# A change to a kernel

A Trainium2 kernel in raw Bass. Each change is traced through the code before it is run; then its result is given, and at the end why.

## The inputs

From the reference program:

~~~python
kernel_name = 'mk_gnn_preln_d4_gnn_r16_1c521f'
~~~

The reference program's inputs, by name, type and shape:

~~~text
x: float32 [3125, 256]
src: int32 [103125]
dst: int32 [103125]
edge_attr_18: float32 [103125, 18]
edge_attr_64: float32 [103125, 64]
edge_type_8: int32 [103125]
edge_weight: float32 [103125]
L0_gnn_Wqkv: float32 [256, 512]
L0_gnn_bqkv: float32 [512]
L0_gnn_Wk_rpe: float32 [18, 128]
L0_gnn_bk_rpe: float32 [128]
L0_gnn_Wq_rpe: float32 [18, 128]
L0_gnn_bq_rpe: float32 [128]
L1_gnn_Wq: float32 [256, 256]
L1_gnn_bq: float32 [256]
L1_gnn_Wk: float32 [256, 256]
L1_gnn_bk: float32 [256]
L1_gnn_Wv: float32 [256, 256]
L1_gnn_bv: float32 [256]
L1_gnn_We: float32 [64, 32]
L1_gnn_be: float32 [32]
L1_gnn_Wo: float32 [256, 256]
L1_gnn_bo: float32 [256]
L1_gnn_ln1_g: float32 [256]
L1_gnn_ln1_b: float32 [256]
L1_gnn_ln2_g: float32 [256]
L1_gnn_ln2_b: float32 [256]
L1_gnn_W1: float32 [256, 1024]
L1_gnn_b1: float32 [1024]
L1_gnn_W2: float32 [1024, 256]
L1_gnn_b2: float32 [256]
L1_gnn_alpha: float32 [1]
L1_gnn_beta: float32 [1]
L2_gnn_weight: float32 [8, 256, 256]
L2_gnn_gamma: float32 [256]
L2_gnn_beta: float32 [256]
L3_gnn_W: float32 [256, 256]
L3_gnn_attn_l: float32 [4, 64]
L3_gnn_attn_r: float32 [4, 64]
L3_gnn_bias: float32 [256]
~~~

## The kernel

This version passes the check below. Parts that the changes do not touch are left out, as marked.

~~~python
from contextlib import ExitStack, contextmanager
import concourse.bass as bass
from concourse import mybir
F32 = mybir.dt.float32
BF16 = mybir.dt.bfloat16
I32 = mybir.dt.int32
ALU = mybir.AluOpType
ACT = mybir.ActivationFunctionType
AX_X = mybir.AxisListType.X
P = 128
N, DIM, E = 3125, 256, 103125
BN = P - 2
# ... lines 13 to 15 left out
G = 8
# ... lines 17 to 22 left out
PAIRS = G // 2
BUFS, BUFS2 = 4, 6
BLANK_LO = 200.0
BLANK_SEG = 4000.0
EP = T * P
# ... lines 28 to 32 left out
BIG = 1e30
DEN_EPS = 1e-16
GROUP = 5
MOST_HEADS = 16
GROUPS = NB // GROUP
# ... lines 38 to 45 left out
        self.kind, self.heads, self.order = kind, heads, order
        self.q_width, self.koff = q_width, koff
# ... lines 48 to 50 left out
def phase(nc, label):
    sems = []
    with ExitStack() as ctx:
# ... lines 54 to 58 left out
            def sem(name):
                s = nc.alloc_semaphore(f"{label}_{name}")
                sems.append(s)
                return s
            @staticmethod
            def block():
                return nc.Block()
        yield Ph
        nc.clear_and_free_semaphores(sems)
        nc.all_engine_barrier()
# ... lines 69 to 77 stand in the diff
        with ph.block() as block:
            @block.gpsimd
            def _(pool):
                n = [0]
# ... lines 82 to 85 left out
                for ident in (C.ident, C.ident_b):
                    link(pool.memset(ident[:], 0.0))
                    link(pool.affine_select(out=ident[:], in_=ident[:], compare_op=ALU.not_equal, fill=1.0,
# ... lines 89 to 118 left out
def sort_all(nc, C, A, x, by_src, by_dst, projected, kv0, q0):
    ps = C.psum
# ... lines 121 to 129 left out
    QW = q0.shape[2]
    QSCALE = 8 ** -0.5
    def at(j, b):
        return lambda k, o: j * (ROUND * k) + (b * k + o)
# ... lines 134 to 150 left out
    with phase(nc, "sort") as ph:
# ... lines 152 to 158 left out
        for i, K in enumerate(keys_of):
# ... lines 160 to 183 left out
        earlier = ph.sbuf("earlier", [P, 2, P], BF16)
# ... lines 185 to 312 left out
        with ph.block() as block:
# ... lines 314 to 351 left out
            def _(pe):
                pe.matmul(ps[0:NB, 0, 0:P], C.zeros_b[:, 0:NB], C.zeros_b[:], start=True, stop=False,
                          skip_group_check=True)
                def count(ready, r, steps_in):
# ... lines 356 to 366 left out
                pe.matmul(ps[0:NB, 0, 0:P], C.zeros_b[:, 0:NB], C.zeros_b[:], start=False, stop=True,
                          skip_group_check=True).then_inc(sums, 1)
                lay_out_sums(pe, 0)
        def scatter(K, attr_dram, words, beside):
            O, A_, rec = K.order, K.order.attrs, K.rec
# ... lines 372 to 390 left out
            with ph.block() as block:
# ... lines 392 to 464 left out
                def _(dve):
# ... lines 466 to 476 left out
                    def body(j, b, ahead, tail):
                        n, u = at(j, b), b % 2
                        for h in range(2):
                            dve.wait_ge(keys_ready, n(2, h + 1))
                            for c in range(4 * h, 4 * h + 4):
                                first, mates = (0, P) if c % 2 else (1, 0)
# ... lines 483 to 551 left out
        class FirstPass:
# ... lines 553 to 577 left out
            def count(pe, u, tiles):
# ... lines 579 to 609 left out
            def tensor_end(cls, pe):
# ... lines 611 to 613 left out
                pe.matmul(ps[0:NB, TABLE, P:2 * P], C.zeros_b[:, 0:NB], C.zeros_b[:], start=False, stop=True,
                          skip_group_check=True).then_inc(sums, 1)
# ... lines 616 to 670 left out
        class SecondPass:
# ... lines 672 to 685 left out
            def vector(dve, j, b, tail):
# ... lines 687 to 702 left out
                if b == 3:
                    dve.wait_ge(qkv_done, j + 1)
                    dve.wait_ge(kv_stored, j * 16)
                    dve.scalar_tensor_tensor(out=q0[:, bass.ds(j, 1), :].rearrange("p o w -> p (o w)"), in0=ps[:, SPARE, 0:QW], scalar=QSCALE,
                                             in1=qkv_b[:, 0:QW], op0=ALU.mult, op1=ALU.add).then_inc(qkv_staged, 1)
                    dve.tensor_tensor(kv_row[:], ps[:, SPARE, QW:QW + KV], qkv_b[:, QW:QW + KV], ALU.add).then_inc(qkv_staged, 1)
# ... lines 709 to 739 left out
            def scalar(act, j, b, d, tail):
# ... lines 741 to 749 left out
                if b == 2 and d == 1:
                    act.wait_ge(cur_turned, j + 1)
                    act.copy(cur_t[:], ps[:, SPARE, 0:2 * P].rearrange("p (k e) -> p k e", k=2)).then_inc(cur_copied, 1)
# ... lines 753 to 760 left out
        with ph.block() as block:
            @block.sync
            def _(sp):
                with nc.allow_non_contiguous_dma(reason="one word per tile"):
                    for i, K in enumerate(keys_of):
                        O = K.order
# ... lines 767 to 794 left out
def make_constants(nc, ctx):
    def sb(name, shape, dt=F32):
        return ctx.enter_context(nc.sbuf_tensor(name, shape, dt))
    C = Consts()
    C.psum = ctx.enter_context(nc.psum_tensor("banks", [P, 8, 512], F32))
    C.ident, C.ident_b = sb("ident", [P, P]), sb("ident_b", [P, P], BF16)
    C.lower, C.upper = sb("lower", [P, P]), sb("upper", [P, P])
    C.ones, C.to_next = sb("ones", [P, P]), sb("to_next", [P, P])
    C.zeros_b = sb("zeros_b", [P, P], BF16)
    C.iota, C.iota_i, C.iota_b = sb("iota", [P, P]), sb("iota_i", [P, P], I32), sb("iota_b", [P, P], BF16)
    C.columns, C.minus_p = sb("columns", [P, 2, P]), sb("minus_p", [P, 1])
    C.far_blank = sb("far_blank", [P, DIM + 2 * MOST_HEADS])
    C.far_blanked = nc.alloc_semaphore("far_blanked")
    return C
def make_order(nc, ctx, label, attrs, width, **words):
    def sb(name, shape, dt=F32):
        return ctx.enter_context(nc.sbuf_tensor(f"{label}_{name}", shape, dt))
    O = Order(label, attrs, width, **words)
    O.rec = nc.dram_tensor(f"{label}_records", (EP, width), F32, kind="Internal").ap()
    O.has_edges = sb("has_edges", [P, NB])
    O.duo_block = sb("duo_block", [1, STEPS], I32)
    O.cont_key, O.cont_all = sb("cont_key", [P, TB]), sb("cont_all", [P, TB * P])
    O.blank = sb("blank", [P, G, width])
    O.blanked = nc.alloc_semaphore(f"{label}_blanked")
    return O
def blocks_of(eng, O, j, b, bufs):
    word = eng.value_load(O.duo_block[0:1, bass.ds(j * bufs + b, 1)])
    return [((word >> (5 * m)) & 31).with_bounds(min_val=0, max_val=NB - 1) for m in range(PAIRS)]
def edge_layer(nc, C, L, label, tab, q, acc, weights):
    kind, H, O, koff = L.kind, L.heads, L.order, L.koff
    MW, OW, ps = L.msg_width, L.out_width, C.psum
    word0 = 0 if kind < 3 else O.attrs
    RW = O.width - word0
    seg, lo, idx = (O.words[w] - word0 for w in ("seg", "lo", "idx"))
# ... lines 829 to 839 stand in the diff
    HELD = 4
    ROUNDS = -(-STEPS // UNROLL)
    FINAL = STEPS - (ROUNDS - 1) * UNROLL
    def at(j, b):
        return lambda k, o: j * (UNROLL * k) + (b * k + o)
    def size(j):
        return FINAL if isinstance(j, int) and j == ROUNDS - 1 else UNROLL
    def first_steps(j, b, n):
        return isinstance(j, int) and j * UNROLL + b < n
# ... lines 849 to 852 left out
    def after(j, b, lead):
        if b + lead < size(j):
            return j, b + lead
        return None if isinstance(j, int) and j == ROUNDS - 1 else (j + 1, b + lead - UNROLL)
# ... lines 857 to 867 left out
    def lagging(j, b, lag):
        if b < size(j):
            return before(j, b, lag)
        return (j, b - lag) if b - lag < FINAL else None
    with phase(nc, label) as ph:
        rec = ph.sbuf("rec", [P, UNROLL, G, RW])
        reci = rec[:].bitcast(I32)
        kv = ph.sbuf("kv", [P, BUFS, G, koff + OW])
        hot = ph.sbuf("hot", [P, 2, G, P])
        hot_t = ph.sbuf("hot_t", [P, 2, G, P], HOT)
# ... lines 878 to 882 left out
        seg_wide = ph.sbuf("seg_wide", [P, G, H])
        pen = ph.sbuf("pen", [HG, 3, P + 1])
        run_max = ph.sbuf("run_max", [HG, P])
        seg_max = ph.sbuf("seg_max", [HG, P])
        last_max = ph.sbuf("last_max", [HG, P])
        below = ph.sbuf("below", [HG, P])
        expo = ph.sbuf("expo", [HG, P])
        score = ph.sbuf("score", [P, G, H])
        score_raw = ph.sbuf("score_raw", [P, G, H])
        pair_sums = ph.sbuf("pair_sums", [P, HELD, PAIRS, OW])
        if kind == 0:
            K = G // 2 * O.width
            w_attr = ph.sbuf("w_attr", [K, 2, 2 * QW])
            attr_t = ph.sbuf("attr_t", [K, 2, 2, P])
# ... lines 897 to 902 left out
        rec_in = [ph.sem(f"rec_in{i}") for i in range(UNROLL // LOAD)]
        gathered = [[ph.sem(f"gathered{b}{h}") for h in range(2)] for b in range(BUFS)]
        gathers_begun = ph.sem("gathers_begun")
        cols_ready = ph.sem("cols_ready")
        lo_rows = ph.sem("lo_rows")
        lo_apart = ph.sem("lo_apart")
# ... lines 909 to 914 stand in the diff
        score_turned = ph.sem("score_turned")
        below_done = ph.sem("below_done")
        max_kept = ph.sem("max_kept")
        exp_done = ph.sem("exp_done")
        exp_turned = ph.sem("exp_turned")
        tail_copied = ph.sem("tail_copied")
# ... lines 921 to 926 left out
        sums_copied = ph.sem("sums_copied")
        ends_out = ph.sem("ends_out")
        added = ph.sem("added")
        acc_kept = ph.sem("acc_kept")
        dve_set = ph.sem("dve_set")
# ... lines 932 to 938 stand in the diff
                if kind == 0:
                    sp.wait_ge(cleared, 1)
                    for c in range(G // 2):
                        for i, (w, bias) in enumerate(weights):
                            r0 = c * O.width
                            cols = slice(i * QW, i * QW + QW)
                            sp.dma_start(w_attr[r0:r0 + O.attrs, c % 2, cols], w).then_inc(weights_in, 16)
                            r0 += O.words["one"]
                            sp.dma_start(w_attr[r0:r0 + 1, c % 2, cols], bias.rearrange("(o n) -> o n", o=1)).then_inc(weights_in, 16)
                records = O.rec.rearrange("(t p) w -> p t w", p=P)
                def body(j, b):
# ... lines 950 to 952 left out
                    if not first_steps(j, b, UNROLL):
                        sp.wait_ge(score_done, at(j, b)(1, some) - UNROLL)
                    sp.dma_start(rec[:, b:b + some].rearrange("p s c w -> p (s c) w"),
                                 records[:, bass.ds(j * (UNROLL * G) + b * G, some * G), word0:O.width]).then_inc(rec_in[b // LOAD], 16)
                steps(sp, body)
            @block.gpsimd
            def _(pool):
                if kind == 0:
                    pool.memset(w_attr[:], 0.0).then_inc(cleared, 1)
                def body(j, b):
                    r = b % BUFS
                    pool.wait_ge(rec_in[b // LOAD], j * 16 + 16)
                    for c in range(G):
                        if c % 4 == 0:
                            if not first_steps(j, b, BUFS):
                                pool.wait_ge(summed, at(j, b)(PAIRS, c // 2 + 2) - BUFS * PAIRS)
# ... lines 969 to 974 left out
            def _(pe):
# ... lines 976 to 979 left out
                def spread_lo(j, b, h):
# ... lines 981 to 985 left out
                    elif not first_steps(j, b, 1):
                        pe.wait_ge(lo_apart, n(2, h) - 1)
                    for c in range(4):
                        last = pe.matmul(ps[:, LO_BANKS[h], P * c:P * c + P], lo_b[:, 4 * h + c:4 * h + c + 1].to_broadcast([P, P]),
                                         C.ident_b[:], start=True, stop=True)
                    last.then_inc(lo_rows, 1)
                def front(j, b):
                    n = at(j, b)
# ... lines 994 to 1011 stand in the diff
                    if kind == 3:
                        pe.wait_ge(hot_t_ready, n(2, 2))
                        pe.wait_ge(edges_used, n(1, 0))
                        for c in range(G):
                            last = pe.matmul(ps[:, 1, 3 * H * c:3 * H * c + 3 * H], hot_t[:, b % 2, c, :],
# ... lines 1017 to 1051 stand in the diff
                    pe.wait_ge(max_kept, n(1, 1))
                    ahead = after(j, b, 2)
                    if ahead and kind == 1:
# ... lines 1055 to 1069 stand in the diff
                            last = pe.matmul(ps[:, 6 + m % 2, 0:OW], hot[:, b % 2, c, :], kv[:, b % BUFS, c, koff:koff + OW],
                                             start=(c % 2 == 0), stop=(kind != 1 and c % 2 == 1))
                        if kind != 1:
                            last.then_inc(summed, 1)
                def with_past(j, b, m):
                    n = at(j, b)
                    block = blocks_of(pe, O, j, b, UNROLL)[m]
                    if not (first_steps(j, b, 1) and m == 0):
                        pe.wait_ge(acc_kept, n(PAIRS, m))
# ... lines 1079 to 1088 stand in the diff
                    ahead, beyond = (after(j, b, 1), after(j, b, 2)) if inside else (None, None)
                    if inside:
                        expand(j, b, (2,))
                    if older:
# ... lines 1093 to 1097 left out
                    if inside:
# ... lines 1099 to 1111 left out
                    if ahead:
                        expand(*ahead, (1,))
                    if beyond:
                        front(*beyond)
                    if oldest and kind == 1:
                        with_past(*oldest, 3)
                def body_by_halves(j, b):
# ... lines 1119 to 1128 stand in the diff
                        spread_lo(*ahead, 1)
# ... lines 1130 to 1136 stand in the diff
                        front(*beyond)
                def body_by_heads(j, b):
                    inside = b < size(j)
                    older, oldest = lagging(j, b, 1), lagging(j, b, 2)
                    ahead, beyond = (after(j, b, 1), after(j, b, 2)) if inside else (None, None)
# ... lines 1142 to 1162 left out
            def _(act):
                ends_rows = C.ends[0:T, 0:OW].rearrange("(i q) w -> q i w", q=2)
                def columns(j, b):
                    act.wait_ge(rec_in[b // LOAD], j * 16 + 16)
                    act.copy(lo_b[:], rec[:, b, :, lo])
                    act.copy(seg_wide[:], rec[:, b, :, seg:seg + 1].to_broadcast([P, G, H])).then_inc(cols_ready, 1)
                def part(j, b, h):
                    act.wait_ge(lo_rows, at(j, b)(2, h + 1))
                    act.activation(apart[:, 4 * h:4 * h + 4, :], ps[:, LO_BANKS[h], :].rearrange("p (c e) -> p c e", c=4), ACT.Abs,
                                   bias=C.minus_p[:]).then_inc(lo_apart, 1)
                def hot_rows(j, b, h):
                    n = at(j, b)
                    if not first_steps(j, b, 2):
                        act.wait_ge(at_edges, n(DU, 0) - DU)
                    act.wait_ge(lo_apart, n(2, h + 1))
                    act.activation(hot_t[:, b % 2, 4 * h:4 * h + 4, :], apart[:, 4 * h:4 * h + 4, :], ACT.Relu, bias=1.0, scale=-1.0
                                   ).then_inc(hot_t_ready, 1)
# ... lines 1180 to 1193 stand in the diff
                    for c in range(G):
                        last = act.activation(off[:, c, :], C.columns[:, c % 2, :], ACT.Abs, bias=column[:, b % 2, c:c + 1], scale=-1.0)
                    last.then_inc(off_ready, 1)
                    if between:
                        move_sums(*between, (2,))
                    if not first_steps(j, b, 2):
                        act.wait_ge(summed, n(PAIRS, 0) - PAIRS)
                    act.wait_ge(off_ready, n(1, 1))
                    act.activation(hot[:, b % 2], off[:], ACT.Relu, bias=1.0, scale=-1.0).then_inc(hot_ready, 1)
                def exponentials(j, b):
                    act.wait_ge(below_done, at(j, b)(1, 1))
# ... lines 1205 to 1210 stand in the diff
                    n = at(j, b)
                    if 0 in pairs and b % HELD == 0:
                        act.wait_ge(ends_out, j * (UNROLL // HELD * 16) + b // HELD * 16)
                    blocks = blocks_of(act, O, j, b, UNROLL) if kind == 1 else None
                    for m in pairs:
                        act.wait_ge(summed, n(PAIRS, m + 1))
                        if kind == 1:
                            act.copy(acc[:, bass.ds(blocks[m], 1), :].rearrange("p o w -> p (o w)"), ps[:, 6 + m % 2, 0:OW]
                                     ).then_inc(acc_kept, 1)
                            act.copy(pair_sums[ENDS:P, b % HELD, m, :], ps[ENDS:P, 6 + m % 2, 0:OW]).then_inc(sums_copied, 1)
                            continue
                        if not first_steps(j, b, 1):
                            act.wait_ge(added, n(PAIRS, m) - (PAIRS - 1))
                        act.copy(pair_sums[:, b % HELD, m, :], ps[:, 6 + m % 2, 0:OW]).then_inc(sums_copied, 1)
                    if PAIRS - 1 in pairs and (b % HELD == HELD - 1 or b == size(j) - 1):
                        held = b % HELD + 1
                        act.wait_ge(sums_copied, n(PAIRS, PAIRS))
                        act.dma_start(ends_rows[:, bass.ds(at(j, b + 1 - held)(PAIRS, 0), held * PAIRS), :],
                                      pair_sums[BN:P, 0:held].rearrange("p s m w -> p (s m) w")).then_inc(ends_out, 16)
                act.wait_ge(dve_set, 2)
                columns(0, 0)
# ... lines 1232 to 1237 stand in the diff
                def body(j, b):
                    inside = b < size(j)
                    older, oldest = lagging(j, b, 1), lagging(j, b, 2)
                    ahead, beyond = (after(j, b, 1), after(j, b, 2)) if inside else (None, None)
# ... lines 1242 to 1249 left out
                    if older:
                        exponentials(*older)
                    if oldest:
# ... lines 1253 to 1258 stand in the diff
                    if older and kind < 3:
                        tails(*older)
                    if older:
# ... lines 1262 to 1272 left out
            def _(dve):
                dve.memset(acc[:], 0.0).then_inc(dve_set, 1)
                dve.memset(pen[:], -BIG).then_inc(dve_set, 1)
# ... lines 1276 to 1287 left out
                def tie(j, b):
                    n = at(j, b)
                    dve.tensor_tensor(tied[:], rec[:, b, :, seg], O.cont_all[:, bass.ds(n(G, 0), G)], ALU.is_equal).then_inc(placed, 1)
                def place(j, b):
                    n = at(j, b)
                    if not first_steps(j, b, 2):
                        dve.wait_ge(off_ready, n(1, 0) - 1)
                    dve.wait_ge(placed, n(2, 1))
                    dve.scalar_tensor_tensor(out=column[:, b % 2, :], in0=tied[:], scalar=float(BN), in1=rec[:, b, :, lo],
                                             op0=ALU.mult, op1=ALU.max).then_inc(placed, 1)
                def scan(j, b, beside):
                    n = at(j, b)
# ... lines 1300 to 1306 stand in the diff
                    dve.wait_ge(scanned, n(2, 1))
                    dve.tensor_tensor_scan(seg_max[:, ::-1], behind[:, 1:P + 1][:, ::-1], run_max[:, ::-1], -BIG,
                                           ALU.add, ALU.max).then_inc(scanned, 1)
# ... lines 1310 to 1312 left out
                    dve.wait_ge(exp_turned, n(1, 0))
                    dve.tensor_tensor(below[:], sc_t, seg_max[:], ALU.subtract).then_inc(below_done, 1)
                    dve.scalar_tensor_tensor(out=last_max[:], in0=behind[:, 1:P + 1], scalar=0.0, in1=seg_max[:],
                                             op0=ALU.is_lt, op1=ALU.mult).then_inc(max_kept, 1)
                def add_sums(j, b, blocks, m):
                    n = at(j, b)
                    dve.wait_ge(sums_copied, n(PAIRS, m + 1))
                    if not (first_steps(j, b, 1) and m == 0):
                        dve.wait_ge(added, n(PAIRS, m))
                    rows = acc[:, bass.ds(blocks[m], 1), :].rearrange("p o w -> p (o w)")
                    dve.tensor_tensor(rows, pair_sums[:, b % HELD, m, :], rows, ALU.add).then_inc(added, 1)
                def weigh(j, b, h):
                    if h == 0:
                        dve.wait_ge(tail_copied, at(j, b)(1, 1))
                    t, r = slice(4 * h, 4 * h + 4), b % BUFS
                    v4 = kv[:, r, t, koff:koff + DIM].rearrange("p c (h d) -> p c h d", h=H)
                    exps = kv[:, r, t, koff + DIM:koff + MW]
                    if kind == 3:
                        exps = ps[:, 0, 2 * P:2 * P + HG].rearrange("p (c h) -> p c h", h=H)[:, t]
# ... lines 1332 to 1337 stand in the diff
                        dve.wait_ge(at_edges, n(1, 1))
                        dve.tensor_reduce(right[:], ps[:, 1, 0:3 * HG].rearrange("p (g i h) -> p g h i", g=G, i=3), AX_X, ALU.add
# ... lines 1340 to 1349 stand in the diff
                        ep = rec[:, b, t, 0:dh].unsqueeze(2).to_broadcast([P, 4, H, dh])
# ... lines 1351 to 1362 stand in the diff
                        dve.wait_ge(edges_used, n(1, 1))
                        dve.tensor_tensor(score_raw[:], kv[:, r, :, 0:H], right[:], ALU.add).then_inc(keyed, 1)
                        if between:
                            between()
                        dve.wait_ge(keyed, n(1, 1))
                        dve.wait_ge(score_turned, n(1, 0))
# ... lines 1369 to 1375 stand in the diff
                        dve.tensor_reduce(score[:], products, AX_X, ALU.add).then_inc(score_done, 1)
                        if between:
                            between()
                        return
                    dve.tensor_reduce(score_raw[:], products, AX_X, ALU.add).then_inc(keyed, 1)
                    if between:
                        between()
                    dve.wait_ge(keyed, n(keyed_links, 3))
                    dve.wait_ge(score_turned, n(1, 0))
                    wt = rec[:, b, :, O.words["weight"]:O.words["weight"] + 1].to_broadcast([P, G, H])
                    dve.tensor_tensor(score[:], score_raw[:], wt, ALU.mult).then_inc(score_done, 1)
                def body(j, b):
                    inside = b < size(j)
# ... lines 1389 to 1395 left out
                    blocks = blocks_of(dve, O, *gone, UNROLL) if gone else None
# ... lines 1397 to 1427 left out
def relation_sums(nc, C, O, label, tab, acc):
    word0 = O.attrs
    RW = O.width - word0
    lo, idx = O.words["lo"] - word0, O.words["rel"] - word0
    ps = C.psum
    BUFS = BUFS2
    UNROLL = 2 * BUFS
# ... lines 1435 to 1439 left out
    def at(j, b):
        return lambda k, o: j * (UNROLL * k) + (b * k + o)
# ... lines 1442 to 1453 left out
    with phase(nc, label) as ph:
        rec = ph.sbuf("rec", [P, UNROLL, G, RW])
        reci = rec[:].bitcast(I32)
        rows = ph.sbuf("rows", [P, BUFS, G, DIM])
        hot = ph.sbuf("hot", [P, SETS, G, P])
        cleared = ph.sem("cleared")
        rec_in = [ph.sem(f"rec_in{i}") for i in range(UNROLL // LOAD)]
        gathered = [[ph.sem(f"gathered{b}{h}") for h in range(2)] for b in range(BUFS)]
# ... lines 1462 to 1465 left out
        with ph.block() as block:
            @block.sync
            def _(sp):
                records = O.rec.rearrange("(t p) w -> p t w", p=P)
                def body(j, b, ahead):
# ... lines 1471 to 1473 left out
                    if not opening(j, b, UNROLL):
                        sp.wait_ge(step_summed, at(j, b)(1, some) - UNROLL)
                    sp.dma_start(rec[:, b:b + some].rearrange("p s c w -> p (s c) w"),
                                 records[:, bass.ds(j * (UNROLL * G) + b * G, some * G), word0:O.width]).then_inc(rec_in[b // LOAD], 16)
                steps(sp, body)
            @block.gpsimd
            def _(pool):
                def body(j, b, ahead):
                    r = b % BUFS
                    pool.wait_ge(rec_in[b // LOAD], j * 16 + 16)
                    if not opening(j, b, BUFS):
                        pool.wait_ge(step_summed, at(j, b)(1, 1) - BUFS)
# ... lines 1486 to 1507 left out
            def _(dve):
# ... lines 1509 to 1520 left out
                def body(j, b, ahead):
# ... lines 1522 to 1529 left out
                    blocks = blocks_of(dve, O, j, b, UNROLL)
# ... lines 1531 to 1537 left out
class Parts:
    def __init__(self, ph, L, far_dram):
        H, OW = L.heads, L.out_width
# ... lines 1541 to 1603 left out
        pool.indirect_dma_start(S.far_dram, bass.IndirectOffsetOnAxis(ap=S.row_i[:, k:k + 1], axis=0), S.sums[:, k, :], None
                                ).then_inc(S.far_out, 16)
def load_parts(sp, S):
    sp.wait_ge(S.far_out, 16 * TB)
    sp.wait_ge(S.far_cleared, 1)
    for g in range(GROUPS):
        rows = S.far_dram[GROUP * g * BN:GROUP * (g + 1) * BN, :]
# ... lines 1611 to 1628 left out
def maxima(dve, L, S, home):
    H, MW = L.heads, L.msg_width
# ... lines 1631 to 1636 left out
def group_scales(dve, L, S, home, has_edges, g):
    H, MW = L.heads, L.msg_width
# ... lines 1639 to 1653 left out
def group_join(dve, L, S, home, g, done, extra=0):
# ... lines 1655 to 1680 left out
def split_parts(nc, C, L, ph, S, beside=Alone):
    H, O, MW, OW, ps = L.heads, L.order, L.msg_width, L.out_width, C.psum
    dh = DIM // H
    with ph.block() as block:
# ... lines 1685 to 1721 left out
        def _(dve):
# ... lines 1723 to 1731 left out
            for i in range(TB):
                first = same_column(i, i)
# ... lines 1734 to 1773 left out
        last = dve.bn_aggr(out=M.moments[:, b, :], in_=M.stats[:, b, :])
# ... lines 1775 to 1786 left out
def join_and_project(nc, C, L, label, far_dram, home, x, tables, x_kept, h_kept, ln, weights, key_bias, q_scale, heads):
    ps, O = C.psum, L.order
# ... lines 1789 to 1791 left out
    with phase(nc, label) as ph:
        S = Parts(ph, L, far_dram)
# ... lines 1794 to 1865 left out
        with ph.block() as block:
# ... lines 1867 to 1913 left out
            def _(act):
# ... lines 1915 to 1923 left out
                for t in range(GROUPS + 1):
                    g = t
                    inside = g < GROUPS
# ... lines 1927 to 1949 left out
            def _(dve):
# ... lines 1951 to 1962 left out
                for t in range(GROUPS + 1):
                    g = t
                    inside = g < GROUPS
                    if inside:
                        group_scales(dve, L, S, home, O.has_edges, g)
                        group_join(dve, L, S, home, g, x_added, 1)
                        rows = x[:, group_of(g), :]
# ... lines 1970 to 1993 left out
def join_and_forward(nc, C, L, label, far_dram, home, x, rel, x_kept, h_kept, out_w, out_b, alpha_dram, ln, w1, b1, w2, b2, beta_dram, rel_w):
    ps, O = C.psum, L.order
# ... lines 1996 to 2004 left out
    with phase(nc, label) as ph:
        S = Parts(ph, L, far_dram)
# ... lines 2007 to 2084 left out
        with ph.block() as block:
# ... lines 2086 to 2125 left out
            def _(pe):
                count = {"turn": 0, "out": 0, "forward": 0, "tables": 0}
# ... lines 2128 to 2185 left out
                for stage_name, g in stages_of_forward():
                    first, last_block = GROUP * g, GROUP * g + GROUP - 1
# ... lines 2188 to 2221 left out
            def _(act):
# ... lines 2223 to 2254 left out
                for stage_name, g in stages_of_forward():
                    first, last_block = GROUP * g, GROUP * g + GROUP - 1
# ... lines 2257 to 2322 left out
    ps = C.psum
# ... lines 2324 to 2528 left out
def combine(nc, C, L, label, far_dram, home, target, bias_dram, out):
    O = L.order
    with phase(nc, label) as ph:
        S = Parts(ph, L, far_dram)
# ... lines 2533 to 2549 left out
        with ph.block() as block:
            @block.sync
            def _(sp):
                for g in range(GROUPS):
                    b0, blocks = g * GROUP, GROUP - (g == GROUPS - 1)
# ... lines 2555 to 2563 left out
            def _(dve):
                maxima(dve, L, S, home)
                dve.wait_ge(bias_added, GROUPS)
                for g in range(GROUPS):
                    group_scales(dve, L, S, home, O.has_edges, g)
                    group_join(dve, L, S, home, g, x_added, 1)
                    rows = target[:, group_of(g), :]
                    dve.tensor_tensor(rows, rows, home[:, group_of(g), 0:DIM], ALU.add).then_inc(x_added, 1)
def build(nc, A, out):
    with ExitStack() as ctx:
        C = make_constants(nc, ctx)
        by_src = make_order(nc, ctx, "by_src", 18, 32, one=18, seg=19, lo=20, idx=21)
        by_dst = make_order(nc, ctx, "by_dst", 32, 40, seg=32, lo=33, idx=34, rel=35, weight=36)
        C.orders = (by_src, by_dst)
        x = ctx.enter_context(nc.sbuf_tensor("x", [P, NB, DIM], F32))
        def table(name, rows, cols):
            return nc.dram_tensor(name, (rows, cols), F32, kind="Internal").ap()
        build_constants(nc, C)
        C.ends = table("ends", TB * P, DIM + 2 * MOST_HEADS)
        C.far_tables = [(heads, table(f"far{i}", FAR_ROWS + TB * P, DIM + 2 * heads))
                        for i, heads in enumerate((16, 8, A["L3_gnn_attn_l"].shape[0]))]
# ... lines 2585 to 2587 left out
        L = Layer(0, H0, by_src, P, P)
        with nc.sbuf_tensor("acc0", [P, NB, L.out_width], F32) as acc:
# ... lines 2590 to 2598 left out
        L = Layer(1, H1, by_dst, DIM, DIM)
        with nc.sbuf_tensor("acc1", [P, NB, L.out_width], F32) as acc:
# ... lines 2601 to 2608 left out
        L = Layer(3, H3, by_dst, H3, H3)
        with nc.sbuf_tensor("right3", [P, NB, H3], F32) as right:
# ... lines 2611 to 2614 left out
            with nc.sbuf_tensor("acc3", [P, NB, L.out_width], F32) as acc:
# ... lines 2616 to 2638 left out
~~~

## The check

Each version is built for the chip and then run in the instruction-level simulator with its race detector on. The run must end, and the outputs must be finite and agree with the reference within bounds. A version can fail by a data race, a semaphore race, a deadlock, NaN or inf, wrong values, a read of memory that it has not written, or a refusal by the build. The simulator fills memory that was never written with NaN and refuses most reads of bytes that still belong to an earlier tile.

## Change 1, to the kernel above

~~~diff
--- before.py
+++ after.py
@@ -69,9 +69,7 @@
 def bc(ap, n):
     return ap.unsqueeze(len(ap.shape)).to_broadcast([*ap.shape, n])
 def repeated(eng, count):
-    yield 0
-    with eng.Fori(1, count) as step:
-        yield step
+    return range(count)
 def build_constants(nc, C):
     with phase(nc, "const") as ph:
         pool_step = ph.sem("pool_step")
@@ -829,11 +827,14 @@
     HG = G * H
     dh = DIM // H
     QW = L.q_width
-    DU = PAIRS if kind < 3 else 1
+    DU = {0: 2, 1: PAIRS, 3: 1}[kind]
     HOT = F32 if kind < 3 else BF16
     BANKS = (1, 2, 5)
-    LO_BANKS = (3, 3) if kind < 3 else (3, 2)
-    SEG_BANK = {0: 4, 1: 0, 3: 5}[kind]
+    HALF_BANKS = (1, 3)
+    LO_BANKS = {0: (5, 5), 1: (3, 3), 3: (3, 2)}[kind]
+    SEG_BANK = {1: 0, 3: 5}.get(kind)
+    SCORE_AT = (0, 2 * P) if kind == 0 else (4, P)
+    EXP_AT = 3 * P if kind == 0 else 2 * P
     UNROLL = 12
     LOAD = 4
     ENDS = 96
@@ -909,6 +910,8 @@
         hot_t_ready = ph.sem("hot_t_ready")
         front_turned = ph.sem("front_turned")
         front_copied = ph.sem("front_copied")
+        seg_turned = ph.sem("seg_turned")
+        attrs_copied = ph.sem("attrs_copied")
         at_edges = ph.sem("at_edges")
         edges_used = ph.sem("edges_used")
         score_done = ph.sem("score_done")
@@ -932,7 +935,7 @@
         keyed = ph.sem("keyed")
         scanned = ph.sem("scanned")
         parts_ready = ph.sem("parts_ready")
-        keyed_links = {0: 4, 1: 3, 3: 1}[kind]
+        keyed_links = {0: 2, 1: 3, 3: 1}[kind]
         with ph.block() as block:
             @block.sync
             def _(sp):
@@ -994,18 +997,46 @@
                     spread_lo(j, b, 0)
                     if kind == 3:
                         spread_lo(j, b, 1)
+                    if kind == 0:
+                        pe.wait_ge(attrs_copied, n(1, 0))
+                        if not first_steps(j, b, 3):
+                            pe.wait_ge(below_done, n(1, 1) - 3)
+                            pe.wait_ge(tail_copied, n(1, 1) - 3)
+                        for u in range(2):
+                            last = pe.transpose(ps[0:K, 0, P * u:P * u + P],
+                                                rec[:, b, 4 * u:4 * u + 4, :].rearrange("p c w -> p (c w)"), C.ident[:])
+                        last.then_inc(front_turned, 1)
+                        return
                     pe.wait_ge(front_copied, n(1, 0))
-                    if not first_steps(j, b, 3):
-                        if kind == 0:
-                            pe.wait_ge(below_done, n(1, 1) - 3)
-                        if kind < 3:
-                            pe.wait_ge(tail_copied, n(1, 1) - 3)
-                    if kind == 0:
-                        for u in range(2):
-                            pe.transpose(ps[0:K, 0, P * u:P * u + P],
-                                         rec[:, b, 4 * u:4 * u + 4, :].rearrange("p c w -> p (c w)"), C.ident[:])
+                    if kind == 1 and not first_steps(j, b, 3):
+                        pe.wait_ge(tail_copied, n(1, 1) - 3)
                     pe.matmul(ps[0:HG, SEG_BANK, 0:P], seg_wide[:].rearrange("p g h -> p (g h)"), C.to_next[:],
                               start=True, stop=True).then_inc(front_turned, 1)
+                def turn_seg(j, b):
+                    n = at(j, b)
+                    pe.wait_ge(front_copied, n(1, 0))
+                    if not first_steps(j, b, 4):
+                        pe.wait_ge(sums_copied, n(PAIRS, 1) - 3 * PAIRS)
+                    pe.matmul(ps[0:HG, 6, OW:OW + P], seg_wide[:].rearrange("p g h -> p (g h)"), C.to_next[:],
+                              start=True, stop=True).then_inc(seg_turned, 1)
+                def expand_half(j, b, h):
+                    n = at(j, b)
+                    blocks = blocks_of(pe, O, j, b, UNROLL)
+                    first = HALF_BANKS[h]
+                    if not first_steps(j, b, 1):
+                        pe.wait_ge(edges_used, n(2, h) - 1)
+                    pe.wait_ge(attrs_copied, n(1, 1))
+                    for i in range(2):
+                        mine = slice(K // 2 * i, K // 2 * i + K // 2)
+                        pe.matmul(ps[:, first + i, :], attr_t[mine, b % 2, h, :], w_attr[mine].rearrange("k c w -> k (c w)"),
+                                  start=True, stop=False, skip_group_check=True)
+                    pe.wait_ge(hot_t_ready, n(2, h + 1))
+                    for i in range(2):
+                        rows = q[:, bass.ds(blocks[2 * h + i], 1), :].rearrange("p o w -> p (o w)")
+                        for c in range(2):
+                            last = pe.matmul(ps[:, first + i, 2 * QW * c + QW:2 * QW * c + 2 * QW], hot_t[:, b % 2, 4 * h + 2 * i + c, :], rows,
+                                             start=False, stop=(c == 1), skip_group_check=True)
+                    last.then_inc(at_edges, 1)
                 def expand(j, b, pairs):
                     n = at(j, b)
                     blocks = blocks_of(pe, O, j, b, UNROLL)
@@ -1017,35 +1048,30 @@
                                              q_parts[:, bass.ds(blocks[c // 2], 1)].rearrange("p o i h -> p (o i h)"), start=True, stop=True)
                         last.then_inc(at_edges, 1)
                         return
-                    if kind == 0:
-                        if not (isinstance(j, int) and j == 0 and PAIRS * b + pairs[1] < 3):
-                            pe.wait_ge(edges_used, n(PAIRS, pairs[1]) - 2)
-                        pe.wait_ge(front_copied, n(1, 1))
-                        for m in pairs:
-                            mine = slice(K // 2 * (m % 2), K // 2 * (m % 2) + K // 2)
-                            pe.matmul(ps[:, BANKS[(PAIRS * b + m) % 3], :], attr_t[mine, b % 2, m // 2, :],
-                                      w_attr[mine].rearrange("k c w -> k (c w)"), start=True, stop=False, skip_group_check=True)
                     for m in pairs:
                         bank = BANKS[(PAIRS * b + m) % 3]
                         out = ps[:, bank, :].rearrange("p (c w) -> p c w", c=2)
                         rows = q[:, bass.ds(blocks[m], 1), :].rearrange("p o w -> p (o w)")
-                        if kind == 1 and not (isinstance(j, int) and j == 0 and PAIRS * b + m < 3):
+                        if not (isinstance(j, int) and j == 0 and PAIRS * b + m < 3):
                             pe.wait_ge(edges_used, n(PAIRS, m) - 2)
                         pe.wait_ge(hot_t_ready, n(2, m // 2 + 1))
                         for c in range(2):
-                            last = pe.matmul(out[:, c, 2 * P - QW:2 * P], hot_t[:, b % 2, 2 * m + c, :], rows, start=(kind == 1),
-                                             stop=(kind == 1 or c == 1), skip_group_check=True)
+                            last = pe.matmul(out[:, c, :], hot_t[:, b % 2, 2 * m + c, :], rows, start=True, stop=True,
+                                             skip_group_check=True)
                         last.then_inc(at_edges, 1)
                 def turn_scores(j, b):
                     n = at(j, b)
                     pe.wait_ge(score_done, n(1, 1))
                     ahead = after(j, b, 2)
                     if ahead and kind == 0:
-                        pe.wait_ge(front_copied, at(*ahead)(1, 1))
+                        pe.wait_ge(attrs_copied, at(*ahead)(1, 1))
                     if not first_steps(j, b, 1):
                         pe.wait_ge(below_done, n(1, 0))
+                        if kind == 0:
+                            pe.wait_ge(tail_copied, n(1, 0))
                     pe.sem_inc(turns_begun, 1)
-                    pe.transpose(ps[0:HG, 4, P:2 * P], score[:].rearrange("p g h -> p (g h)"), C.ident[:]).then_inc(score_turned, 1)
+                    bank, c0 = SCORE_AT
+                    pe.transpose(ps[0:HG, bank, c0:c0 + P], score[:].rearrange("p g h -> p (g h)"), C.ident[:]).then_inc(score_turned, 1)
                 def turn_back(j, b):
                     n = at(j, b)
                     pe.wait_ge(exp_done, n(1, 1))
@@ -1055,15 +1081,23 @@
                         pe.wait_ge(front_copied, at(*ahead)(1, 1))
                     if not first_steps(j, b, 1):
                         pe.wait_ge(tail_copied, n(1, 0))
+                    if kind == 0 and not first_steps(j, b, 1):
+                        pe.wait_ge(sums_copied, n(PAIRS, 2) - PAIRS)
                     pe.sem_inc(turns_begun, 1)
-                    pe.transpose(ps[:, 0, 2 * P:2 * P + HG], expo[:], C.ident[0:HG, 0:HG])
-                    pe.transpose(ps[:, 0, 2 * P + HG:2 * P + 2 * HG], last_max[:], C.ident[0:HG, 0:HG]).then_inc(exp_turned, 1)
+                    pe.transpose(ps[:, 0, EXP_AT:EXP_AT + HG], expo[:], C.ident[0:HG, 0:HG])
+                    bank, c0 = (7, OW) if kind == 0 else (0, EXP_AT + HG)
+                    pe.transpose(ps[:, bank, c0:c0 + HG], last_max[:], C.ident[0:HG, 0:HG]).then_inc(exp_turned, 1)
                 def sums(j, b, h):
                     n = at(j, b)
                     if h == 0:
                         pe.wait_ge(hot_ready, n(1, 1))
                     pe.wait_ge(msg_done, n(2, h + 1))
+                    newer, newest = after(j, b, 1), after(j, b, 3)
                     for m in (2 * h, 2 * h + 1):
+                        if kind == 0 and m == 2 and newest:
+                            pe.wait_ge(front_copied, n(1, 1) + 3)
+                        if kind == 0 and m == 3 and newer:
+                            pe.wait_ge(tail_copied, n(1, 1) + 1)
                         if not (first_steps(j, b, 1) and m < 2):
                             pe.wait_ge(sums_copied, n(PAIRS, m) - 1)
                         for c in (2 * m, 2 * m + 1):
@@ -1079,10 +1113,15 @@
                     pe.matmul(ps[:, 6 + m % 2, 0:OW], C.ident[0:BN, :],
                               acc[0:BN, bass.ds(block, 1), :].rearrange("p o w -> p (o w)"), start=False, stop=True).then_inc(summed, 1)
                 front(0, 0)
+                if kind == 0:
+                    turn_seg(0, 0)
                 if kind < 3:
                     spread_lo(0, 0, 1)
                 front(0, 1)
-                expand(0, 0, range(2))
+                if kind == 0:
+                    expand_half(0, 0, 0)
+                else:
+                    expand(0, 0, range(2))
                 def body(j, b):
                     inside = b < size(j)
                     older, oldest = lagging(j, b, 1), lagging(j, b, 2)
@@ -1119,10 +1158,10 @@
                     inside = b < size(j)
                     older, oldest = lagging(j, b, 1), lagging(j, b, 2)
                     ahead, beyond = (after(j, b, 1), after(j, b, 2)) if inside else (None, None)
+                    if inside:
+                        expand_half(j, b, 1)
                     if older:
                         turn_scores(*older)
-                    if inside:
-                        expand(j, b, (2, 3))
                     if oldest:
                         sums(*oldest, 0)
                     if ahead:
@@ -1130,7 +1169,8 @@
                     if older:
                         turn_back(*older)
                     if ahead:
-                        expand(*ahead, (0, 1))
+                        turn_seg(*ahead)
+                        expand_half(*ahead, 0)
                     if oldest:
                         sums(*oldest, 1)
                     if beyond:
@@ -1180,14 +1220,20 @@
                 def front(j, b):
                     n = at(j, b)
                     act.wait_ge(front_turned, n(1, 1))
-                    if not first_steps(j, b, 3):
-                        act.wait_ge(max_kept, n(1, 0) - 2)
-                    last = act.mul(pen[:, b % 3, 1:P], ps[0:HG, SEG_BANK, 1:P], BIG)
                     if kind == 0:
                         if not first_steps(j, b, 2):
                             act.wait_ge(at_edges, n(DU, 0) - DU)
-                        last = act.copy(attr_t[:, b % 2], ps[0:K, 0, 0:2 * P].rearrange("k (h e) -> k h e", h=2))
-                    last.then_inc(front_copied, 1)
+                        act.copy(attr_t[:, b % 2], ps[0:K, 0, 0:2 * P].rearrange("k (h e) -> k h e", h=2)).then_inc(attrs_copied, 1)
+                        return
+                    if not first_steps(j, b, 3):
+                        act.wait_ge(max_kept, n(1, 0) - 2)
+                    act.mul(pen[:, b % 3, 1:P], ps[0:HG, SEG_BANK, 1:P], BIG).then_inc(front_copied, 1)
+                def penalties(j, b):
+                    n = at(j, b)
+                    act.wait_ge(seg_turned, n(1, 1))
+                    if not first_steps(j, b, 3):
+                        act.wait_ge(max_kept, n(1, 0) - 2)
+                    act.mul(pen[:, b % 3, 1:P], ps[0:HG, 6, OW + 1:OW + P], BIG).then_inc(front_copied, 1)
                 def one_hot(j, b, between=None):
                     n = at(j, b)
                     act.wait_ge(placed, n(2, 2))
@@ -1205,6 +1251,12 @@
                     act.activation(expo[:], below[:], ACT.Exp).then_inc(exp_done, 1)
                 def tails(j, b):
                     act.wait_ge(exp_turned, at(j, b)(1, 1))
+                    if kind == 0:
+                        r = b % BUFS
+                        act.copy(kv[:, r, :, koff + DIM:koff + MW], ps[:, 0, EXP_AT:EXP_AT + HG].rearrange("p (c h) -> p c h", c=G))
+                        act.copy(kv[:, r, :, koff + MW:koff + OW], ps[:, 7, OW:OW + HG].rearrange("p (c h) -> p c h", c=G)
+                                 ).then_inc(tail_copied, 1)
+                        return
                     act.copy(kv[:, b % BUFS, :, koff + DIM:koff + OW].rearrange("p c (i h) -> p i c h", i=2),
                              ps[:, 0, 2 * P:2 * P + 2 * HG].rearrange("p (i c h) -> p i c h", i=2, c=G)).then_inc(tail_copied, 1)
                 def move_sums(j, b, pairs):
@@ -1232,6 +1284,8 @@
                 for h in range(2):
                     part(0, 0, h)
                 front(0, 0)
+                if kind == 0:
+                    penalties(0, 0)
                 for h in range(2):
                     hot_rows(0, 0, h)
                 columns(0, 1)
@@ -1253,6 +1307,8 @@
                         move_sums(*oldest, (0, 1))
                     if ahead and kind < 3:
                         part(*ahead, 1)
+                        if kind == 0:
+                            penalties(*ahead)
                         hot_rows(*ahead, 1)
                     if beyond:
                         columns(*beyond)
@@ -1300,7 +1356,8 @@
                     behind = pen[:, b % 3]
                     dve.wait_ge(score_turned, n(1, 1))
                     dve.wait_ge(front_copied, n(1, 1))
-                    sc_t = ps[0:HG, 4, P:2 * P]
+                    bank, c0 = SCORE_AT
+                    sc_t = ps[0:HG, bank, c0:c0 + P]
                     dve.tensor_tensor_scan(run_max[:], behind[:, 0:P], sc_t, -BIG, ALU.add, ALU.max).then_inc(scanned, 1)
                     if beside:
                         tie(*beside)
@@ -1332,6 +1389,9 @@
                     dve.tensor_tensor(v4, v4, bc(exps, dh), ALU.mult).then_inc(msg_done, 1)
                 def bank_of(b, m):
                     return ps[:, BANKS[(PAIRS * b + m) % 3], :].rearrange("p (c w) -> p c w", c=2)
+                def half_of(h):
+                    first = HALF_BANKS[h]
+                    return ps[:, first:first + 2, :].rearrange("p k (c w) -> p (k c) w", c=2)
                 def key_half(j, b, h):
                     n, r = at(j, b), b % BUFS
                     if kind == 3 and h == 0:
@@ -1340,10 +1400,9 @@
                                           ).then_inc(edges_used, 1)
                     dve.wait_ge(gathered[r][h], turn_of(j, b) * 64 + 64)
                     if kind == 0:
-                        for m in (2 * h, 2 * h + 1):
-                            k2 = kv[:, r, 2 * m:2 * m + 2, 0:QW]
-                            dve.wait_ge(at_edges, n(PAIRS, m + 1))
-                            dve.tensor_tensor(k2, bank_of(b, m)[:, :, 0:QW], k2, ALU.add).then_inc(keyed, 1)
+                        k4 = kv[:, r, 4 * h:4 * h + 4, 0:QW]
+                        dve.wait_ge(at_edges, n(2, h + 1))
+                        dve.tensor_tensor(k4, half_of(h)[:, :, 0:QW], k4, ALU.add).then_inc(keyed, 1)
                     if kind == 1:
                         t = slice(4 * h, 4 * h + 4)
                         k4 = kv[:, r, t, 0:QW].rearrange("p c (h d) -> p c h d", h=H)
@@ -1351,12 +1410,15 @@
                         dve.tensor_tensor(k4, k4, ep, ALU.add).then_inc(keyed, 1)
                 def multiply_half(j, b, h):
                     n, r = at(j, b), b % BUFS
+                    dve.wait_ge(keyed, n(keyed_links, h + 1))
+                    if kind == 0:
+                        k4 = kv[:, r, 4 * h:4 * h + 4, 0:QW]
+                        dve.tensor_tensor(k4, half_of(h)[:, :, QW:2 * QW], k4, ALU.mult).then_inc(edges_used, 1)
+                        return
                     for m in (2 * h, 2 * h + 1):
                         k2 = kv[:, r, 2 * m:2 * m + 2, 0:QW]
-                        dve.wait_ge(keyed, n(keyed_links, m + 1 if kind == 0 else h + 1))
                         dve.wait_ge(at_edges, n(PAIRS, m + 1))
-                        by = bank_of(b, m)[:, :, QW:2 * QW] if kind == 0 else bank_of(b, m)
-                        dve.tensor_tensor(k2, by, k2, ALU.mult).then_inc(edges_used, 1)
+                        dve.tensor_tensor(k2, bank_of(b, m), k2, ALU.mult).then_inc(edges_used, 1)
                 def finish_scores(j, b, between):
                     n, r = at(j, b), b % BUFS
                     if kind == 3:
@@ -1369,7 +1431,7 @@
                         dve.scalar_tensor_tensor(out=score[:], in0=score_raw[:], scalar=0.2, in1=score_raw[:],
                                                  op0=ALU.mult, op1=ALU.max).then_inc(score_done, 1)
                         return
-                    dve.wait_ge(edges_used, n(PAIRS, PAIRS))
+                    dve.wait_ge(edges_used, n(DU, DU))
                     products = kv[:, r, :, 0:QW].rearrange("p g (h d) -> p g h d", h=H)
                     if kind == 0:
                         dve.wait_ge(score_turned, n(1, 0))
~~~

### Trace

**Step 1. The diff in order.**
- `repeated`: one trip plus a `Fori` becomes `range(count)`, so every `j` is an int.
- Constants: `DU` is 2 for kind 0. New `HALF_BANKS = (1, 3)`. Kind 0 `LO_BANKS` is (5, 5), with no `SEG_BANK`. `SCORE_AT` is (0, 256) and `EXP_AT` 384 for kind 0.
- New semaphores `seg_turned` and `attrs_copied`. `keyed_links[0]` is 2.
- PE: `front` is split, with new `turn_seg` (bank 6, columns OW on) and `expand_half` (banks 1,2 and 3,4). `expand` loses kind 0. `turn_scores`, `turn_back` and `sums` gain waits. `last_max` goes to bank 7. The prologue and halves body are reordered.
- ACT: `front` copies only attributes for kind 0, `penalties` is new, `tails` is split.
- DVE: scores come from `SCORE_AT`; `half_of`, `key_half`, `multiply_half` and `finish_scores` go by halves.

**Step 2. Unrolling.** Do helpers misread an int `j` in a middle round? `first_steps` tests `j * UNROLL + b < n`, false for j=1, b=0, n=12. `after` stops only at `ROUNDS - 1`. `at` gives plain integers, and `bass.ds` takes them. Other uses of `repeated` and the body of `steps` are left out. The printed helpers hold.

**Step 3. Shapes, kind 0.** far0 has 16 heads, so H=16, HG=128, QW=128, MW=272, OW=288 and K=4·32=128. Bank 0 holds attributes 0:256, score 256:384, exps 384:512, exactly 512 columns. Seg and `last_max` take 288:416 in banks 6 and 7. Penalties read OW+1:OW+P, 127 columns, matching `pen[..., 1:P]`. `tails` splits 128 into 8×16, matching koff+DIM:koff+MW and koff+MW:koff+OW. All fit.

**Step 4. Expansion values.** For h=1, i=1 the rows 64:128 of `attr_t[..., 1, :]` are tiles 6 and 7. `w_attr` puts them at c%2 = 0 and 1, so they fill columns 0:256 and 256:512 of bank 4. The query goes to 128:256 and 384:512 from `hot_t` index 4+2+c and `blocks[3]`. It accumulates with `start=False` after the full-bank `start=True`, so the bits are set. `half_of` has k step 512 and c step 256, which merge into four 256-wide rows. DVE takes one PSUM and one SBUF input, which the Trainium skill's PSUM page allows. The values match the old arithmetic.

**Step 5. Half-bank reuse.** Does `expand_half(s,h)` overwrite unread banks? It waits `edges_used >= 2s+h-1`. The same half of s-1 is increment 2(s-1)+h+1 = 2s+h-1, which is exact. For s=1, h=0 that is 1; for s=1, h=1 it is 2. The key add precedes each multiply through `keyed`, n(2,h+1). `attr_t` and `hot_t` slots for x wait `at_edges >= 2x-2`, both halves of x-2. Two slots suffice.

**Step 6. PE order, kind 0, body s.** `expand_half(s,1)`, `turn_scores(s-1)`, `sums(s-2,0)`, the second spread for s+1, `turn_back(s-1)`, `turn_seg(s+1)`, `expand_half(s+1,0)`, `sums(s-2,1)`, `front(s+2)`.

**Step 7. Bank 0.** Three kinds of write share it, and ACT and DVE both read it.
- Attributes(s+2) wait `attrs_copied >= s+2`, `below_done >= s` and `tail_copied >= s`, so score and exps of s-1 are read. At s=0 the guard skips x=2, when no score exists. At s=1, x=3 waits for 1, step 0.
- Score(s-1) waits `attrs_copied >= s+2` (attributes of s+1 read), then below and tail of s-2.
- Exps(s-1) follow `exp_done`, which follows `below_done`, DVE's last read.

ACT's attribute read ends before the score is written, and its exp read starts after DVE is done. So even read against read stays apart, as the PSUM page demands.

**Step 8. Bank 6.** `turn_seg(x)` waits `sums_copied >= 4x+1-12`, but skips x<4. At x=3 (s=2) the sums of step 0, m=0 have just been written. Is that copy unordered? `turn_back(1)`, earlier on PE in the same body, waits `sums_copied >= 4+2-4 = 2`. Both m=0 and m=1 of step 0 have therefore been read. The loose guard is harmless.

Next, does `sums(s-2,0)`, m=0, write bank 6 before seg(s) is read? `expand_half(s,1)` waited `hot_t_ready` 2s+2, and ACT issues `penalties(s)` before `hot_rows(s,1)`. ACT is strict FIFO, so the read is done. For m=2 the wait is `front_copied >= (s-2)+1+3 = s+2`, penalties of s+1. At the end `after(...,3)` is None and no seg was written. If the last round had under three steps this would name a missing step. STEPS is left out; pairs of tiles come to at least 403, plus up to 24 for blocks, about 107 steps, which leaves 11.

**Step 9. Bank 7.** `turn_back(s-1)` waits `sums_copied >= 4(s-2)+2`, so m=1 has been read. Before m=3, `tail_copied >= s` says `tails(s-1)` has read `last_max`. At s=2, m=1 skips its own wait, but `turn_scores(1)` waited `tail_copied >= 1`. No overlap remains.

**Step 10. `seg_wide` has one buffer and is now read a body later.** ACT's `columns(s+2)` rewrites it in body s, but `penalties(s+1)` stands ahead of it and waits `seg_turned >= s+2`. In the prologue `penalties(0,0)` precedes `columns(0,1)`. The old value is consumed first.

**Step 11. Cycles.** PE m=3 waits for `tails(s-1)`. ACT reaches it after exponentials(s-1), `move_sums(s-2,(0,1))`, `part`, `penalties`, `hot_rows` and `columns`. Those need PE work already issued: turn_scores, the first sums, spread, turn_seg. `tails` itself needs `turn_back`, also issued. The m=2 and m=3 moves come after `tails` in ACT, so nothing there waits on m=3. `turn_back` waiting on moved sums adds nothing to `tails`, which already queued behind them. From DVE, `expand_half(s,1)` before `turn_scores(s-1)` waits only for multiply(s-1,1), which that score needs too. Prologue: attributes(0), seg(0), spread, then ACT front and penalties; it advances. DVE's full body order is left out, but its new waits on PE are no stricter.

**Step 12. Penalties and other kinds.** `pen[x%3]` waits `max_kept >= x-2`, so x-3 is finished, and scan waits `front_copied >= x+1`. Kind 1: `2P-QW` was 0, so the full-width output is unchanged; EXP_AT 256 and score (4,128) stay; `edges_used` still counts 4. Kind 3 keeps banks 3, 2 and 5. Bank 5 in kind 0 is used only by the lo rows.

**Step 13. Weighing.** No fault is found. The riskiest new access is seg in bank 6 beside the sums with the short guard at x=3, closed by `pe.wait_ge(sums_copied, n(PAIRS, 2) - PAIRS)` in `turn_back`. Remaining doubt lies in the left-out loop uses and the DVE body. The forecast is a pass.

Verdict before the run: it passes the check (chance of passing: 82 in 100).

### Result

The version passed the check. It also gave the right result on a Trainium2 chip.

## Why change 1 passed

A near version failed with a data race:

~~~text
PsumBankConflict: PSUM bank conflict (core 0): PE WRITE(banks) and the earlier Activation READ(banks) both use PSUM bank 6, partitions 0-31, and nothing orders them: the earlier instruction is Activation instruction #3074 and engine PE is only synchronized with Activation instructions through #3072.
Prior Instruction I-52974 : ACT Activation wait:S[edges0_max_kept]>=10 out=[dt.float32@edges0_pen_set+1:[[387, 128], [1, 127]]] in=[dt.float32@banks_set+3361:[[4096, 128], [1, 127]], 0, 1000000000000000000000000000000, 0] func=ActivationFunctionType.Identity  update:S[edges0_front_copied]++1
[cut]
~~~

From that version to this one:

~~~diff
--- before.py
+++ after.py
@@ -1093,5 +1093,5 @@
                         pe.wait_ge(hot_ready, n(1, 1))
                     pe.wait_ge(msg_done, n(2, h + 1))
-                    newer, newest = lagging(j, b + 1, 0), lagging(j, b + 3, 0)
+                    newer, newest = after(j, b, 1), after(j, b, 3)
                     for m in (2 * h, 2 * h + 1):
                         if kind == 0 and m == 2 and newest:
~~~

The easiest place to break is bank 6, which kind 0 now shares between pair sums and the turned segment row. In body s, PE issues `turn_seg` for s+1, then `sums` for s-2, whose m=2 matmul writes the same bank. The PE queue does not order that write after ACT's read in `penalties`. Only `pe.wait_ge(front_copied, n(1, 1) + 3)` does, and it runs only if `newest` is not None. `after(j, b, 3)` crosses into the next round, so the wait stands at every step that has a step three later.

The near version used `lagging(j, b + 3, 0)`. For j=0, b=9 it asks for b=12, which is not below `size(j)` = 12. It then tests 12 < FINAL, which fails as FINAL is at most 12, and returns None. The wait for `front_copied` >= 13 is dropped.

The message fits. `max_kept` >= 10 is n(1, 0) - 2 at step 12, and offset 3361 is 6·512 + 288 + 1, the `OW + 1` column of bank 6. The PE write is likely m=2 of step 9. The message gives the rule: a PE write and an ACT read in one bank and partition group need an order. The PSUM page says the same.

The trace in hindsight. The forecast was right. Step 8 decided it: it names the m=2 wait `front_copied` >= s+2 and ties it to the penalties of s+1. Step 2 supplies the round crossing, noting that `after` stops only at `ROUNDS - 1`. Neither runs the b=9 to 11 trips where the near version broke. Step 13 ranks the short guard at x=3 as riskiest, while the run shows the round edge as a proven break.

Step 8's estimate of 11 steps in the last round rests on the left-out STEPS. Steps 2 and 11 rest partly on left-out loop and DVE lines. The pass settles their doubts for the simulator, and the chip result was also right.

To carry over. When a PSUM bank is shared between two pipelines in an unrolled loop, check that each conditional wait still applies when its partner step lies in the next round. Run the helper that decides it at the last few trips of a middle round.
